# A change to a kernel

A Trainium2 kernel in Tile. Each change is traced through the code before it is run; then its result is given, and at the end why.

## The inputs

From the reference program:

~~~python
kernel_name = 'mk_adj_resnorm_d4_adj_128_c7d676'
~~~

The reference program's inputs, by name, type and shape:

~~~text
x: float32 [2708, 128]
adj: float32 [2708, 2708]
L0_gnn_W: float32 [128, 128]
L0_gnn_a: float32 [256, 1]
L1_gnn_W: float32 [128, 128]
L1_gnn_b: float32 [128]
L2_gnn_W: float32 [128, 128]
L2_gnn_a: float32 [64]
L3_gnn_msg_w: float32 [128, 256]
L3_gnn_msg_b: float32 [128]
L3_gnn_upd_w: float32 [128, 256]
L3_gnn_upd_b: float32 [128]
L3_gnn_ln_w: float32 [128]
L3_gnn_ln_b: float32 [128]
~~~

## The kernel

This version passes the check below. Parts that the changes do not touch are left out, as marked.

~~~python
from contextlib import ExitStack
import concourse.bass as bass
import concourse.tile as tile
from concourse import mybir
from concourse._compat import with_exitstack
from concourse.masks import make_identity
F32 = mybir.dt.float32
BF16 = mybir.dt.bfloat16
U16 = mybir.dt.uint16
FP8 = mybir.dt.float8e5
I32 = mybir.dt.int32
U32 = mybir.dt.uint32
AF = mybir.ActivationFunctionType
ALU = mybir.AluOpType
AX = mybir.AxisListType
PSUM = bass.MemoryType.PSUM
DRAM = bass.MemoryType.DRAM
P = 128
BANK = 512
# ... lines 20 to 25 left out
SLOTS = 24
CAPS = (21, 13, 12, 11, 11, 10, 10, 9, 9, 9, 8, 8, 8, 7, 7, 6, 6, 6, 5, 5, 4, 2)
TABLE = (("kk", 32), ("lane", 128), ("part", 1), ("lt", 128), ("ident", 128))
def table():
    import numpy as np
    p = np.arange(P)[:, None]
    cols = {
        "kk": np.broadcast_to(np.arange(32), (P, 32)),
        "lane": np.broadcast_to(np.arange(P), (P, P)),
        "part": p,
        "lt": p < np.arange(P),
        "ident": p == np.arange(P),
    }
    return np.concatenate([cols[n].astype(np.float32) for n, _ in TABLE], axis=1)
@with_exitstack
def sparse_path(
    ctx: ExitStack,
    tc: tile.TileContext,
    x: bass.AP,
    adj: bass.AP,
    adjT: bass.AP,
    w0: bass.AP,
    a0: bass.AP,
    w1T: bass.AP,
    b1: bass.AP,
    w2: bass.AP,
    a2: bass.AP,
    msgT: bass.AP,
    msg_b: bass.AP,
    updT: bass.AP,
    upd_b: bass.AP,
    ln_w: bass.AP,
    ln_b: bass.AP,
# ... lines 59 to 64 stand in the diff
):
    nc = tc.nc
    N, D = x.shape
    NB = -(-N // P)
    NF = N // P
    NP = NB * P
# ... lines 71 to 79 stand in the diff
        return slice(b * P, (b + 1) * P)
    const = ctx.enter_context(tc.tile_pool(name="s_const", bufs=1))
    small = ctx.enter_context(tc.tile_pool(name="s_small", bufs=3))
    dram = ctx.enter_context(tc.tile_pool(name="s_dram", bufs=1, space=DRAM))
    W_ = 2 * D + 2 * HEADS + 2
    XD = const.tile([P, NB, W_], F32, name="XD")
    X = XD[:, :, :D]
    XP = XD[:, :, D : W_ - 2]
    H = XP[:, :, :D]
    DD = XD[:, :, W_ - 2 :]
    nc.gpsimd.memset(X[:, NF:, :], 0.0)
    for k in (slice(0, NF // 2), slice(NF // 2, NF)):
# ... lines 92 to 94 left out
    nc.sync.dma_start(X[: rows(NF), NF, :], x[NF * P :, :])
    TAB = const.tile([P, sum(w for _, w in TABLE)], F32, name="TAB")
    nc.scalar.dma_start(TAB, consts)
    part, at = {}, 0
    for name, w in TABLE:
        part[name] = TAB[:, at : at + w]
        at += w
    ident = part["ident"]
    def load_row(q, t, src):
        q.dma_start(t, src.partition_broadcast(P))
# ... lines 105 to 119 left out
    for h in range(HEADS):
        k = slice(h * HD, (h + 1) * HD)
# ... lines 122 to 132 left out
    for i, src in enumerate((msg_b, msg_b, upd_b)):
        nc.gpsimd.dma_start(BIAS[:1, i * D : (i + 1) * D], src.partition_broadcast(1))
# ... lines 135 to 139 left out
    nc.gpsimd.tensor_copy(LT, part["lt"])
    ONES = const.tile([P, P], F32, name="ONES")
    nc.vector.memset(ONES, 1.0)
    LANE = const.tile([P, P], BF16, name="LANE")
    nc.gpsimd.tensor_copy(LANE, part["lane"])
    SUM = const.tile([P, NB], F32, name="SUM")
    HALF = const.tile([P, NB], F32, name="HALF")
    nc.gpsimd.memset(HALF, -0.5)
    FL = const.tile([P, 8], F32, name="FL")
    nc.gpsimd.memset(FL, 0.0)
    V = const.tile([P, NB, SLOTS], F32, name="V")
    nc.gpsimd.memset(V, 0.0)
    LIDX = const.tile([P, NB, SLOTS], U32, name="LIDX")
    PERM = const.tile([P, NB], U32, name="PERM")
    PERMF = const.tile([P, NB], F32, name="PERMF")
    RANK = const.tile([P, NB], U32, name="RANK")
    V_, S_, T_, G_ = nc.vector, nc.scalar, nc.tensor, nc.gpsimd
    newest = {}
    def pinned(i):
        e = i.ins.engine
        if e in newest:
            tc.add_manual_dep(
                i.ins, newest[e].name,
                mybir.DependencyInfo(mybir.DependencyClass.NoSync, mybir.DependencyReason.DATA),
                reason="order",
            )
        newest[e] = i.ins
        return i
    def rsqrt(dst, v, shape, tag, keep=lambda i: i):
        y = small.tile(shape, F32, name=f"rs_y{tag}")
        t = small.tile(shape, F32, name=f"rs_t{tag}")
# ... lines 171 to 173 left out
        for step in range(3):
            keep(nc.vector.scalar_tensor_tensor(t, y, -0.5, y, ALU.mult, ALU.mult))
            keep(nc.vector.tensor_tensor(t, t, v, ALU.mult))
            to = dst if step == 2 else y
            keep(nc.vector.scalar_tensor_tensor(to, t, 1.5, y, ALU.add, ALU.mult))
    def norm_sums(bs):
        n = len(bs)
        mean = small.tile([P, n], F32, name=f"ln_a{n}")
        low = small.tile([P, n], F32, name=f"ln_b{n}")
        var = small.tile([P, n], F32, name=f"ln_v{n}")
        rstd = small.tile([P, n], F32, name=f"ln_r{n}")
        away = small.tile([P, n], F32, name=f"ln_m{n}")
        pinned(G_.tensor_scalar(mean, SUM[:, bs[0] : bs[-1] + 1], -1.0 / D, None, ALU.mult))
        pinned(G_.tensor_scalar(low, mean, float(D) ** -0.5, None, ALU.mult))
        def squares():
            for i, b in enumerate(bs):
                junk = small.tile([P, D], F32, name="squares")
                pinned(S_.activation(
                    junk, X[:, b, :], AF.Square, bias=low[:, i : i + 1], scale=float(D) ** -0.5,
                    accum_out=var[:, i : i + 1],
                ))
            pinned(G_.tensor_scalar(var, var, LN_EPS, None, ALU.add))
            pinned(G_.tensor_tensor(rstd, var, HALF[:, :n], ALU.pow))
            pinned(G_.tensor_tensor(away, mean, rstd, ALU.mult))
        def norm():
            for i, b in enumerate(bs):
                pinned(S_.activation(
                    X[:, b, :], X[:, b, :], AF.Identity, bias=away[:, i : i + 1],
                    scale=rstd[:, i : i + 1],
                ))
        return squares, norm
    def groups(n):
        return [range(b, min(b + n, NB)) for b in range(0, NB, n)]
    def transposed(blocks, ps, name="tr_ps"):
        t = ps.tile([P, BANK], F32, name=name)
        for i, b in enumerate(blocks):
            nc.tensor.transpose(t[:, blk(i)], b, ident)
# ... lines 211 to 230 stand in the diff
        nc.vector.tensor_tensor(rest, src, dst[:, :, 0], ALU.subtract)
# ... lines 232 to 238 stand in the diff
        tc.tile_pool(name="s1_ps", bufs=2, space=PSUM) as ps,
        tc.tile_pool(name="s1_w", bufs=1, space=PSUM) as pw,
    ):
        TOP = one.tile([P, NB, NP], FP8, name="TOP")
        nc.vector.memset(TOP.bitcast(F32)[:, :, N // 4 :], 0.0)
        nc.vector.memset(TOP.bitcast(F32)[:, NF, : N // 4], 0.0)
        for bs in groups(4):
            for k in (bs[: NF - bs[0]], bs[NF - bs[0] :]):
                if len(k):
                    r = rows(k[0])
                    nc.sync.dma_start(
# ... lines 250 to 258 stand in the diff
            n = len(bs)
            g = slice(bs[0], bs[-1] + 1)
            xt = transposed([X[:, b, :] for b in bs], ps)
            t = ps.tile([P, 4, D], F32, name="hw_ps")
            for i, b in enumerate(bs):
                nc.tensor.matmul(t[:, i, :], xt[:, blk(i)], W0, start=True, stop=True)
            nc.scalar.copy(H[:, g, :], t[:, :n, :])
            for i, b in enumerate(bs):
                junk = sb.tile([P, D], F32, name="junk")
                nc.vector.scalar_tensor_tensor(
                    junk, t[:, i, :], 1.0, A1, ALU.mult, ALU.mult, accum_out=U[:, b : b + 1]
                )
            parts(UW[:, g, :], U[:, g], sb, n)
        def patterns(bs):
            for jb in bs:
                m = TOP[:, jb, :].bitcast(U16)[:, : N // 2]
                nc.vector.tensor_scalar(m, m, 0x2020, None, ALU.bitwise_and)
                for ib in range(NB):
                    nc.tensor.matmul(
                        ws[:, ib, :], TOP[:, jb, blk(ib)], UW[:, jb, :],
                        start=jb == 0 and ib == 0, stop=jb == NB - 1,
# ... lines 280 to 282 left out
        features(todo[0])
        for i, bs in enumerate(todo):
            if i + 1 < len(todo):
                features(todo[i + 1])
            patterns(bs)
        t = ps.tile([P, BANK], F32, name="tr_ps")
        nc.tensor.transpose(t[:, :P], W2[:, :D], ident)
        w2t = sb.tile([P, D], F32, name="w2t")
        nc.scalar.copy(w2t, t[:, :P])
        t = ps.tile([P, 4, D], F32, name="hw_ps")
        nc.tensor.matmul(t[:, 0, : 2 * HEADS], w2t, AJI, start=True, stop=True)
        nc.scalar.copy(W2[:, D:], t[:, 0, : 2 * HEADS])
# ... lines 295 to 297 left out
        nc.vector.tensor_reduce(e, ACC[:, :, 0:3], AX.X, ALU.add)
        nc.vector.scalar_tensor_tensor(e, e, ALPHA, e, ALU.mult, ALU.max)
        ends = one.tile([P, 2], F32, name="ends")
        nc.vector.tensor_reduce(ends[:, 0:1], e, AX.X, ALU.max)
        nc.vector.tensor_reduce(ends[:, 1:2], e, AX.X, ALU.min)
        nc.vector.tensor_scalar(ends[:, 1:2], ends[:, 1:2], -1.0, None, ALU.mult)
        t = ps.tile([P, BANK], F32, name="tr_ps")
        nc.tensor.transpose(t[:2, :P], ends, ident)
        top = one.tile([2, 1], F32, name="top")
        nc.vector.tensor_reduce(top, t[:2, :P], AX.X, ALU.max)
        two = one.tile([2, 2], F32, name="two")
        nc.vector.tensor_scalar(two, ident[:2, :2], top, None, ALU.mult)
        t = ps.tile([P, 4, D], F32, name="hw_ps")[:, 0, :2]
        nc.tensor.matmul(t, ONES[:2, :], two, start=True, stop=True)
        neg = one.tile([P, 2], F32, name="neg")
        nc.vector.tensor_scalar(neg, t, -1.0, None, ALU.mult)
        nc.scalar.activation(f, e, AF.Exp, bias=neg[:, 0:1])
        parts(F4, f, one, NB)
        span = one.tile([P, 2], F32, name="span")
        nc.vector.tensor_tensor(span[:, 0:1], neg[:, 0:1], neg[:, 1:2], ALU.add)
        nc.vector.tensor_scalar(FL[:, 0:1], span[:, 0:1], -60.0, None, ALU.is_lt)
        nc.vector.tensor_tensor(span[:, 1:2], neg[:, 0:1], neg[:, 1:2], ALU.min)
# ... lines 320 to 326 stand in the diff
            t = room[i][:, at[i] : at[i] + words]
            at[i] += words
            return t if dtype == F32 else t.bitcast(dtype)[:, :n]
        def table_of(t, k):
            return t.rearrange("p (b k) -> p b k", k=k)
        def compare(t, shape, a, b):
            nc.vector.tensor_tensor(
                t, a.unsqueeze(2).to_broadcast(shape), b.unsqueeze(1).to_broadcast(shape),
                ALU.is_equal,
            )
        deg = space(0, NB, F32)
        nc.vector.tensor_scalar(deg, ACC[:, :, 3], K - 1.0, 0.0, ALU.min, ALU.max)
        shape = [P, NB, K]
        oh = table_of(space(0, NB * K, BF16), K)
        compare(oh, shape, deg, part["kk"])
        before = table_of(space(0, (NB + 1) * K, BF16), K)
# ... lines 343 to 345 left out
        longer = [space(0, 2 * K, F32) for _ in range(2)]
# ... lines 347 to 349 left out
        for i, s in enumerate((1, 2, 4, 8, 16)):
# ... lines 351 to 354 left out
        t = ps.tile([P, BANK], F32, name="q_ps")[:, :K]
        nc.tensor.matmul(t, ONES, longer[1][:, :K], start=True, stop=False)
        nc.tensor.matmul(t, LT, all_, start=False, stop=True)
        base = space(0, K, F32)
        nc.vector.tensor_copy(base, t)
        place = table_of(space(0, NB * K, F32), K)
        nc.vector.tensor_tensor(
            place, before[:, :NB, :], base.unsqueeze(1).to_broadcast(shape), ALU.add
# ... lines 363 to 365 left out
        nc.vector.tensor_reduce(rank, place, AX.X, ALU.add)
        ri = space(0, NB, F32).bitcast(I32)
        nc.vector.tensor_copy(ri, rank)
        nc.vector.tensor_copy(RANK, rank)
        hi = space(0, NB, F32).bitcast(I32)
        nc.vector.tensor_scalar(hi, ri, 7, None, ALU.logical_shift_right)
        nc.vector.tensor_scalar(ri, ri, P - 1, None, ALU.bitwise_and)
        hif = space(0, NB, F32)
        nc.vector.tensor_copy(hif, hi)
        lof = space(0, NB, F32)
        nc.vector.tensor_copy(lof, ri)
        A = table_of(space(1, NB * P, BF16), P)
        for b in range(NB):
            nc.vector.tensor_scalar(A[:, b, :], LANE, lof[:, b : b + 1], None, ALU.is_equal)
        shape = [P, NB, NB]
        on = table_of(space(1, NB * NB, BF16), NB)
        compare(on, shape, hif, part["kk"][:, :NB])
        B = space(1, 2 * NB * NB, BF16).rearrange("p (b a k) -> p b a k", a=2, k=NB)
        nc.vector.tensor_tensor(
            B[:, :, 0, :], on, part["kk"][:, :NB].unsqueeze(2).to_broadcast(shape), ALU.mult
        )
        nc.vector.tensor_scalar(B[:, :, 1, :], on, part["part"], None, ALU.mult)
        t = ps.tile([P, BANK], F32, name="q_ps")[:, : 2 * NB]
        for b in range(NB):
            nc.tensor.matmul(
                t, A[:, b, :], B[:, b, :, :].rearrange("p a b -> p (a b)"),
                start=b == 0, stop=b == NB - 1,
            )
# ... lines 394 to 420 stand in the diff
        def firsts(bs):
            g = slice(bs[0], bs[-1] + 1)
            j = small.tile([P, NB], F32, name="jf")[:, g]
            up = small.tile([P, NB], F32, name="up")[:, g]
# ... lines 425 to 435 stand in the diff
                pinned(nc.vector.max(V[:, b, 0:8], t))
                yield 1.0
            else:
                c = junk.tile([P, 16 * 8], F32, name="cand")[:, : 8 * pieces]
                for k in range(pieces):
                    at = slice((N - 1) * k // pieces, (N - 1) * (k + 1) // pieces)
                    pinned(nc.vector.max(c[:, 8 * k : 8 * k + 8], t[:, at]))
                for k in range(rounds):
                    o = V[:, b, 8 * k : 8 * k + 8]
                    pinned(nc.vector.max(o, c))
                    if k < rounds - 1:
                        pinned(nc.vector.match_replace(c, o, c, -1.0))
                yield 1.0 + 0.1 * rounds
# ... lines 449 to 465 stand in the diff
        tc.tile_pool(name="l_z", bufs=1, space=PSUM) as pz,
        tc.tile_pool(name="l_t", bufs=2, space=PSUM) as pt,
    ):
        short = junk.tile([P, BANK], F32, name="short")
        nc.gpsimd.memset(short, 0.0)
        signs = [junk.tile([P, 3 * BANK], BF16, name=f"sign{i}") for i in range(2)]
        passes = entries(nat, junk)
        due = [0.0]
        def search(n):
            due[0] += n
            while due[0] > 0.0:
                done = next(passes, None)
                if done is None:
                    break
                due[0] -= done
        def scaled(jb):
            pinned(S_.activation(H[:, jb, :], H[:, jb, :], AF.Copy, scale=f[:, jb : jb + 1]))
        def finish(layer, bs, sT):
            n = len(bs)
            g = slice(bs[0], bs[-1] + 1)
            o = pt.tile([P, BANK], F32, name="o_ps")
            for j in range(n):
                pinned(T_.transpose(o[:, blk(j)], sT[:, blk(j)], ident))
            yield
# ... lines 490 to 497 stand in the diff
                    X[:, b, :], y[:, j, :] if layer else o[:, blk(j)],
                    1.0 if layer else RZ[:, b : b + 1], X[:, b, :], ALU.mult, ALU.add,
                    accum_out=SUM[:, b : b + 1],
                ))
            squares, norm = norm_sums(bs)
            yield
            yield
            squares()
            yield
            yield
            norm()
            yield
            o = pt.tile([P, BANK], F32, name="o_ps")
            for j, b in enumerate(bs):
                pinned(T_.transpose(o[:, blk(j)], X[:, b, :], ident))
            yield
            xt = small.tile([P, BANK], F32, name="xt")
            pinned(S_.copy(xt[:, : n * P], o[:, : n * P]))
            yield
            if layer:
                K = D + 2 * HEADS
                ts = []
                for k in range(0, n, 2):
                    m = min(2, n - k)
                    t = pt.tile([P, BANK], F32, name="q_ps")[:, : 2 * K]
                    ts.append((k, m, t.rearrange("p (b k) -> p b k", k=K)))
                    for i in range(m):
                        pinned(T_.matmul(
                            ts[-1][2][:, i, :], xt[:, blk(k + i)], W2, start=True, stop=True
                        ))
                yield
                for k, m, t in ts:
                    b = bs[0] + k
# ... lines 531 to 537 stand in the diff
                for b in bs:
                    i = G_.indirect_dma_start(
                        TS, bass.IndirectOffsetOnAxis(ap=RANK[:, b : b + 1], axis=0),
                        XD[:, b, :], None,
                    )
                    tc.declare_no_dep(i.ins, group="TS", reason="each row has a place of its own")
                    tc.add_to_no_dep_group("TS", i.ins)
            else:
                t = pt.tile([P, BANK], F32, name="q_ps").rearrange("p (b k) -> p b k", k=D)
                for i in range(n):
# ... lines 548 to 596 stand in the diff
            def step():
                for s in list(drain):
# ... lines 599 to 667 stand in the diff
                sums = RZ[:, g]
                nb = len(blocks)
                pinned(V_.tensor_copy(CNT[:, g], z[:, :nb, 3]))
                pinned(V_.tensor_reduce(sums, z[:, :nb, 0:3], AX.X, ALU.add))
# ... lines 672 to 689 stand in the diff
    OWN = late.tile([P, NB, W_], F32, name="OWN")
    X3 = late.tile([P, NB, D], F32, name="X3")
    with (
        tc.tile_pool(name="l2", bufs=1) as one,
        tc.tile_pool(name="l2b", bufs=2) as sb,
        tc.tile_pool(name="l2_ps", bufs=2, space=PSUM) as ps,
    ):
        sets = (range(0, 6), range(6, 12), range(12, 18), range(18, NB))
        gas = {}
        for k, bs in enumerate(sets):
            ga = gas[k] = one.tile([P, len(bs), D + HEADS], F32, name=f"ga{k}")
            for i, b in enumerate(bs):
                pinned(G_.indirect_dma_start(
                    ga[:, i, :], None, TA, bass.IndirectOffsetOnAxis(ap=LIDX[:, b, 0:1], axis=0)
                ))
        for k, bs in enumerate(sets):
# ... lines 706 to 716 left out
        pinned(V_.tensor_tensor(
            up, j, PERMF.unsqueeze(2).to_broadcast([P, NB, SLOTS - 1]), ALU.is_ge
# ... lines 719 to 722 left out
        pinned(V_.tensor_scalar(C, ident, 1.0 / D, None, ALU.subtract))
        t = ps.tile([P, BANK], F32, name="tr_ps")
        pinned(T_.matmul(t[:, :D], C, WD, start=True, stop=True))
        pinned(S_.copy(WC, t[:, :D]))
        AM = one.tile([P, NB, 2], F32, name="AM")
        pinned(V_.tensor_scalar(AM[:, :, 1], V[:, :, 0], 1.0, MASK, ALU.subtract, ALU.mult))
        E = one.tile([P, NB, 2, HEADS], F32, name="E")
        mid = [None] * len(sets)
        def scaled_scores(k, i):
            g = slice(sets[k][0], sets[k][-1] + 1)
            e = E[:, g, i, :]
            pinned(V_.scalar_tensor_tensor(
                e, e, HSCALE, AM[:, g, i].unsqueeze(2).to_broadcast([P, len(sets[k]), HEADS]),
                ALU.mult, ALU.add,
            ))
        def own_scores(k):
            g = slice(sets[k][0], sets[k][-1] + 1)
# ... lines 740 to 745 left out
        def shares(k):
            n = len(sets[k])
            g = slice(sets[k][0], sets[k][-1] + 1)
# ... lines 749 to 753 left out
            pinned(V_.tensor_tensor(
                e, e, top.unsqueeze(2).to_broadcast([P, n, 2, HEADS]), ALU.subtract
            ))
            p = sb.tile([P, 6, 2, HEADS], F32, name="p", bufs=3)[:, :n]
            pinned(S_.activation(p, e, AF.Exp))
# ... lines 759 to 761 left out
        def rows2(k):
            bs = sets[k]
            n = len(bs)
            g = slice(bs[0], bs[-1] + 1)
# ... lines 766 to 771 left out
            pinned(V_.tensor_tensor(
                vh, vh, top.unsqueeze(3).to_broadcast([P, n, HEADS, HD]), ALU.mult
# ... lines 774 to 776 left out
            for lo in range(0, n, 4):
                some = bs[lo : lo + 4]
                t = ps.tile([P, BANK], F32, name="tr_ps")
                for i, b in enumerate(some):
                    pinned(T_.transpose(t[:, blk(i)], XO[:, b, :], ident))
                ts.append((lo, len(some), t))
            t = sb.tile([P, 4, 6], F32, name="sums", bufs=4)[:, :, :n]
            pinned(V_.tensor_reduce(t[:, 0], XO[:, g], AX.X, ALU.add))
# ... lines 785 to 787 left out
        def squares(k):
            bs = sets[k]
            ts, t = mid[k]
            for i, b in enumerate(bs):
                junk = small.tile([P, D], F32, name="squares")
                pinned(S_.activation(
                    junk, XO[:, b, :], AF.Square, bias=t[:, 1, i : i + 1], scale=float(D) ** -0.5,
# ... lines 795 to 797 left out
            for lo, m, tr in ts:
                xt = small.tile([P, BANK], F32, name="xt")
                pinned(S_.copy(xt[:, : m * P], tr[:, : m * P]))
                z = ps.tile([P, 4, D], F32, name="d_ps", bufs=4)
                for i in range(m):
                    pinned(T_.matmul(z[:, i, :], xt[:, blk(i)], WC, start=True, stop=True))
                zs.append((lo, m, z))
            mid[k] = zs, t
        def roots(k):
# ... lines 807 to 809 left out
            rsqrt(t[:, 3], t[:, 2], [P, n], f"2_{n}", pinned)
            pinned(V_.tensor_tensor(t[:, 0], t[:, 0], t[:, 3], ALU.mult))
        def rows3(k):
# ... lines 813 to 815 left out
            for lo, m, z in zs:
                for i in range(m):
                    pinned(S_.activation(
                        yd[:, lo + i, :], z[:, i, :], AF.Copy, scale=t[:, 3, lo + i : lo + i + 1]
                    ))
            for i, b in enumerate(bs):
                i = G_.indirect_dma_start(
                    TD, bass.IndirectOffsetOnAxis(ap=PERM[:, b : b + 1], axis=0), yd[:, i, :], None
# ... lines 824 to 826 left out
        def norm3(k):
            zs, t = mid[k]
            for i, b in enumerate(sets[k]):
                pinned(S_.activation(
                    X3[:, b, :], XO[:, b, :], AF.Identity, bias=t[:, 0, i : i + 1],
                    scale=t[:, 3, i : i + 1],
                ))
        last = len(sets) - 1
# ... lines 835 to 850 left out
    SETS = ((0, 4), (4, 8), (8, 12), (12, 16), (16, 19), (19, 22))
    with (
        tc.tile_pool(name="l3", bufs=1) as one,
        tc.tile_pool(name="l3_g", bufs=4) as gp,
        tc.tile_pool(name="l3_w", bufs=2) as wp,
        tc.tile_pool(name="l3_o", bufs=3) as op,
        tc.tile_pool(name="l3_s", bufs=3) as sb,
        tc.tile_pool(name="l3_ps", bufs=2, space=PSUM) as ps,
    ):
# ... lines 860 to 897 left out
        def product(t, parts):
            for n, (a, b) in enumerate(parts):
                pinned(T_.matmul(t, a, b, start=n == 0, stop=n == len(parts) - 1))
# ... lines 901 to 955 left out
        def norms(i):
            lo, hi = SETS[i]
# ... lines 958 to 983 left out
        def stores(k):
            while ready and ready[0][0] <= k:
                _, b, h = ready.pop(0)
# ... lines 987 to 1014 left out
def general_path(
# ... lines 1016 to 1033 left out
):
    nc = tc.nc
    N, D = x.shape
    NB = -(-N // P)
    NF = N // P
    NC = -(-N // BANK)
    HD = D // HEADS
    HSCALE = float(HD) ** -0.5
    def rows(b):
        return min(P, N - b * P)
    def cols(c):
        return slice(c * BANK, min(N, (c + 1) * BANK))
    const = ctx.enter_context(tc.tile_pool(name="const", bufs=1))
    small = ctx.enter_context(tc.tile_pool(name="small", bufs=4))
    dram = ctx.enter_context(tc.tile_pool(name="scratch", bufs=1, space=DRAM))
    ident = const.tile([P, P], F32, name="ident")
    make_identity(nc, ident)
    X = const.tile([P, NB, D], F32, name="X")
    XT = const.tile([P, N], F32, name="XT")
    H = const.tile([P, NB, D], F32, name="H")
# ... lines 1054 to 1117 left out
    def project(b, w, ps, name="pj_ps"):
# ... lines 1119 to 1147 left out
    with (
        tc.tile_pool(name="l0a", bufs=1) as sb,
        tc.tile_pool(name="l0a_ps", bufs=2, space=PSUM) as ps,
# ... lines 1151 to 1162 left out
    with (
        tc.tile_pool(name="l0b", bufs=3) as sb,
        tc.tile_pool(name="l0b_ps", bufs=1, space=PSUM) as ps,
    ):
        acc = ps.tile([2, NC * BANK], F32, name="e_ps")
# ... lines 1168 to 1187 left out
    with (
        tc.tile_pool(name="l0c_e", bufs=1) as eb,
        tc.tile_pool(name="l0c", bufs=2) as sb,
        tc.tile_pool(name="l0c_t", bufs=3, space=PSUM) as ps,
        tc.tile_pool(name="l0c_o", bufs=2, space=PSUM) as pso,
    ):
# ... lines 1194 to 1197 left out
        for b in range(NB):
# ... lines 1199 to 1217 left out
            pt = sb.tile([P, NB, P], F32, name="pt")
# ... lines 1219 to 1231 left out
    dinv = const.tile([P, NB], F32, name="dinv")
    with (
        tc.tile_pool(name="l1", bufs=3) as sb,
        tc.tile_pool(name="l1s", bufs=1) as one,
    ):
        d1 = one.tile([P, NB], F32, name="d1")
# ... lines 1238 to 1242 left out
        with tc.tile_pool(name="l1a_ps", bufs=2, space=PSUM) as ps:
# ... lines 1244 to 1252 left out
        with tc.tile_pool(name="l1b_ps", bufs=1, space=PSUM) as ps:
            acc = ps.tile([P, NC * BANK], F32, name="c_ps")
# ... lines 1255 to 1265 left out
        with tc.tile_pool(name="l1c_ps", bufs=4, space=PSUM) as ps:
# ... lines 1267 to 1278 left out
    with (
        tc.tile_pool(name="l2_one", bufs=1) as one,
        tc.tile_pool(name="l2", bufs=2) as sb,
    ):
        sj = one.tile([P, HEADS, N], F32, name="sj")
        si = one.tile([P, NB, HEADS], F32, name="si")
        with (
            tc.tile_pool(name="l2a", bufs=1) as pre,
            tc.tile_pool(name="l2a_ps", bufs=2, space=PSUM) as ps,
# ... lines 1288 to 1314 left out
        with (
            tc.tile_pool(name="l2_t", bufs=3, space=PSUM) as ps,
            tc.tile_pool(name="l2_o", bufs=2, space=PSUM) as pso,
        ):
            for b in range(NB):
                r = rows(b)
                a = sb.tile([P, N], F32, name="a")
                nc.sync.dma_start(a[:r], adj[b * P : b * P + r, :])
                nc.vector.tensor_scalar(a[:r], a[:r], 1.0, MASK, ALU.subtract, ALU.mult)
                for h in range(HEADS):
# ... lines 1325 to 1328 left out
                    top = small.tile([P, 1], F32, name="top")
# ... lines 1330 to 1334 left out
                    total = small.tile([P, 1], F32, name="total")
# ... lines 1336 to 1338 left out
                    pt = sb.tile([P, NB, P], F32, name="pt")
                    transpose_weights(pt, p, r, ps)
                    k2 = slice(h * HD, (h + 1) * HD)
                    o = pso.tile([P, HD], F32, name="o")
                    for k in range(NB):
                        nc.tensor.matmul(
                            o[:r], pt[: rows(k), k, :r], H[: rows(k), k, k2],
# ... lines 1346 to 1353 left out
    d_rows = dram.tile([D, N], F32, name="d_rows")
    with (
        tc.tile_pool(name="l3_one", bufs=1) as one,
    ):
        S = H
        agg = one.tile([P, NB, D], F32, name="agg")
        with (
            tc.tile_pool(name="l3a", bufs=1) as pre,
            tc.tile_pool(name="l3a_ps", bufs=2, space=PSUM) as ps,
        ):
# ... lines 1364 to 1367 left out
            for b in range(NB):
                r = rows(b)
                t = project(b, MA, ps)
                nc.vector.tensor_tensor(S[:r, b, :], t[:r], MSG_B[:r], ALU.add)
        per = -(-NB // 3)
        with (
            tc.tile_pool(name="l3_adj", bufs=1) as ab,
            tc.tile_pool(name="l3_d", bufs=2) as db,
            tc.tile_pool(name="l3_m", bufs=3) as mb,
        ):
            for b0 in range(0, NB, per):
                bs = range(b0, min(b0 + per, NB))
                res = {}
                for b in bs:
                    res[b] = ab.tile([P, N], F32, name=f"adj{b}", tag=f"adj{b - b0}")
                    nc.sync.dma_start(res[b][: rows(b)], adj[b * P : b * P + rows(b), :])
                for d in range(D):
                    row = db.tile([P, N], F32, name="row")
                    nc.sync.dma_start(row, d_rows[d, :].partition_broadcast(P))
                    for b in bs:
                        r = rows(b)
                        m = mb.tile([P, N], F32, name="m")
                        nc.scalar.activation(m[:r], row[:r], AF.Gelu, bias=S[:r, b, d : d + 1])
# ... lines 1391 to 1394 left out
        with (
            tc.tile_pool(name="l3b", bufs=1) as sb,
            tc.tile_pool(name="l3b_ps", bufs=2, space=PSUM) as ps,
        ):
            aggT = sb.tile([P, N], F32, name="aggT")
            transpose_blocks(aggT, agg, ps)
            for b in range(NB):
                r = rows(b)
# ... lines 1403 to 1405 left out
                y = small.tile([P, D], F32, name="y")
# ... lines 1407 to 1411 left out
            for b in range(NB):
                r = rows(b)
                y = small.tile([P, D], F32, name="y")
# ... lines 1415 to 1420 left out
    if NF < NB:
        nc.sync.dma_start(out[NF * P :, :], X[: rows(NF), NF, :])
def off_diagonal(a):
    n = len(a)
    return a.reshape(-1)[1:].reshape(n - 1, n + 1)[:, :-1].reshape(n, n - 1)
def kernel(**inputs):
    import numpy as np
    import concourse.bacc as bacc
    from concourse.bass_utils import run_bass_kernel_spmd
    g = {k: np.asarray(v) for k, v in inputs.items()}
    laid = {
        "x": g["x"],
        "adj": g["adj"],
        "adjT": g["adj"].T,
        "w0": g["L0_gnn_W"],
        "a0": g["L0_gnn_a"],
        "w1T": g["L1_gnn_W"].T,
        "b1": g["L1_gnn_b"],
        "w2": g["L2_gnn_W"],
        "a2": g["L2_gnn_a"].reshape(-1, 1),
        "msgT": g["L3_gnn_msg_w"].T,
        "msg_b": g["L3_gnn_msg_b"],
        "updT": g["L3_gnn_upd_w"].T,
# ... lines 1444 to 1452 stand in the diff
    arrays, args = {}, []
    for name, a in laid.items():
        a = np.ascontiguousarray(a)
        arrays[f"in_{name}"] = a
        args.append(
            nc.dram_tensor(f"in_{name}", a.shape, mybir.dt.from_np(a.dtype), kind="ExternalInput").ap()
        )
    out = nc.dram_tensor("out_x", g["x"].shape, F32, kind="ExternalOutput").ap()
    with tile.TileContext(nc) as tc:
        with tc.tile_pool(name="keep", bufs=1) as keep:
            flag = keep.tile([1, 1], I32, name="flag")
# ... lines 1464 to 1469 stand in the diff
~~~

## The check

Each version is built for the chip and then run in the instruction-level simulator with its race detector on. The run must end, and the outputs must be finite and agree with the reference within bounds. A version can fail by a data race, a semaphore race, a deadlock, NaN or inf, wrong values, a read of memory that it has not written, or a refusal by the build. The simulator fills memory that was never written with NaN and refuses most reads of bytes that still belong to an earlier tile. Tile gives a tile its slot at its first write; tiles of one tag take their slots in the order in which the code first writes them, while other ready work may be reordered; a deadlock over slots is found when the kernel is built.

## Change 1, to the kernel above

~~~diff
--- before.py
+++ after.py
@@ -59,6 +59,8 @@
     adjo: bass.AP,
     diag: bass.AP,
     high: bass.AP,
+    adjL: bass.AP,
+    adjR: bass.AP,
     consts: bass.AP,
     out: bass.AP,
     flag: bass.AP,
@@ -71,9 +73,9 @@
     NC = -(-N // BANK)
     HD = D // HEADS
     HSCALE = float(HD) ** -0.5
-    RESIDENT = 4
     HALVES = (range(0, 3), range(3, NC))
-    FIRST = HALVES[0][-1] * BANK + BANK
+    SIDES = (adjL, adjR)
+    BUFFERS = 10
     def rows(b):
         return min(P, N - b * P)
     def blk(b):
@@ -211,20 +213,18 @@
         xt = small.tile([P, BANK], F32, name="xt")
         nc.scalar.copy(xt[:, : len(blocks) * P], t[:, : len(blocks) * P])
         return xt
+    stage = ExitStack()
+    lists = stage.enter_context(tc.tile_pool(name="s_lists", bufs=1))
+    BACK = lists.tile([P, NB, P], BF16, name="BACK")
+    BLOCK = lists.tile([P, NB, NB], BF16, name="BLOCK")
     HAVE = const.tile([P, NB], F32, name="HAVE")
     CNT = const.tile([P, NB], F32, name="CNT")
-    stage = ExitStack()
-    lists = stage.enter_context(tc.tile_pool(name="s_lists", bufs=1))
-    held = stage.enter_context(tc.tile_pool(name="s_held", bufs=1))
-    S = lists.tile([P, NP], F32, name="S")
-    nc.gpsimd.memset(S[:, N:], 0.0)
     ACC = lists.tile([P, NB, 4], F32, name="ACC")
     UW = lists.tile([P, NB, 4], BF16, name="UW")
     nc.vector.memset(UW[:, :, 3:4], 1.0)
     F4 = lists.tile([P, NB, 4], BF16, name="F4")
     nc.vector.memset(F4[:, :, 3:4], 1.0)
     f = lists.tile([P, NB], F32, name="f")
-    resident = {}
     def parts(dst, src, pool, n):
         rest = pool.tile([P, n], F32, name=f"rest{n}")
         nc.vector.tensor_copy(dst[:, :, 0], src)
@@ -232,7 +232,7 @@
         nc.vector.tensor_copy(dst[:, :, 1], rest)
         nc.vector.tensor_tensor(rest, rest, dst[:, :, 1], ALU.subtract)
         nc.vector.tensor_copy(dst[:, :, 2], rest)
-    incoming = stage.enter_context(tc.tile_pool(name="l_at", bufs=4))
+    incoming = stage.enter_context(tc.tile_pool(name="l_at", bufs=BUFFERS))
     with (
         tc.tile_pool(name="s1", bufs=1) as one,
         tc.tile_pool(name="s1b", bufs=2) as sb,
@@ -250,9 +250,6 @@
                         TOP[:r, k[0] : k[-1] + 1, :N],
                         high[k[0] * P : k[-1] * P + r, :].rearrange("(b p) n -> p b n", p=r),
                     )
-        for jb in range(RESIDENT):
-            a = resident[jb] = held.tile([P, N], F32, name=f"held{jb}")
-            nc.sync.dma_start(a[:, :FIRST], adjT[jb * P : (jb + 1) * P, :FIRST])
         U = one.tile([P, NB], F32, name="U")
         ws = pw.tile([P, NB, 4], F32, name="w_ps")
         def features(bs):
@@ -320,7 +317,7 @@
         nc.vector.tensor_scalar(FL[:, 1:2], span[:, 1:2], -1e6, None, ALU.is_lt)
     def order(ps, nat):
         K = 32
-        room = [nat.tile([P, N - 1], F32, name="nat") for _ in range(2)]
+        room = [nat.tile([P, N], F32, name="nat") for _ in range(2)]
         at = [0, 0]
         def space(i, n, dtype):
             words = n if dtype != BF16 else -(-n // 2)
@@ -394,27 +391,42 @@
         nc.vector.tensor_scalar(PERMF, t[:, :NB], float(P), None, ALU.mult)
         nc.vector.tensor_tensor(PERMF, PERMF, t[:, NB:], ALU.add)
         nc.vector.tensor_copy(PERM, PERMF)
+        nc.vector.tensor_copy(ri, PERMF)
+        nc.vector.tensor_scalar(hi, ri, 7, None, ALU.logical_shift_right)
+        nc.vector.tensor_scalar(ri, ri, P - 1, None, ALU.bitwise_and)
+        nc.vector.tensor_copy(hif, hi)
+        nc.vector.tensor_copy(lof, ri)
+        for b in range(NB):
+            nc.vector.tensor_scalar(BACK[:, b, :], LANE, lof[:, b : b + 1], None, ALU.is_equal)
+        compare(BLOCK, shape, hif, part["kk"][:, :NB])
         self1 = space(0, NB, F32)
         nc.vector.tensor_scalar(self1, DG, 0.0, None, ALU.is_gt)
         nc.vector.tensor_tensor(DD[:, :, 1], ACC[:, :, 3], self1, ALU.subtract)
         nc.vector.tensor_copy(DD[:, :, 0], DG)
-    def degrees(ps, dinv, bs):
-        n = len(bs)
-        t = ps.tile([P, BANK], F32, name="q_ps")[:, : 2 * n].rearrange("p (b k) -> p b k", k=2)
-        for i, b in enumerate(bs):
-            pinned(T_.matmul(t[:, i, :], S[:, blk(b)], ONES[:, :2], start=True, stop=True))
-        def rest():
-            d1 = small.tile([P, n], F32, name=f"d1{n}")
-            pinned(V_.tensor_scalar(d1, t[:, :, 0], 1.0, 1e-30, ALU.add, ALU.max))
-            pinned(G_.tensor_tensor(dinv[:, bs[0] : bs[-1] + 1], d1, HALF[:, :n], ALU.pow))
-        return rest
+    def in_order_of_rows(ps, dst, src):
+        s3 = small.tile([P, NB, 3], BF16, name="back3")
+        parts(s3, src, small, NB)
+        B = lists.tile([P, NB, 3, NB], BF16, name="back_b")
+        for i in range(3):
+            pinned(V_.tensor_tensor(
+                B[:, :, i, :], BLOCK, s3[:, :, i].unsqueeze(2).to_broadcast([P, NB, NB]), ALU.mult
+            ))
+        t = ps.tile([P, BANK], F32, name="q_ps")[:, : 3 * NB]
+        for b in range(NB):
+            pinned(T_.matmul(
+                t, BACK[:, b, :], B[:, b, :, :].rearrange("p a b -> p (a b)"),
+                start=b == 0, stop=b == NB - 1,
+            ))
+        pinned(V_.tensor_reduce(dst, t.rearrange("p (a b) -> p b a", b=NB), AX.X, ALU.add))
+    NAT = 4
+    SD = lists.tile([P, NB], F32, name="SD")
     IX = const.tile([P, NB, SLOTS], U32, name="IX")
     nc.gpsimd.memset(IX, 0)
     def entries(nat, junk):
         tiles = {}
         def load(b):
             if b < NB:
-                t = tiles[b] = nat.tile([P, N - 1], F32, name="nat")
+                t = tiles[b] = nat.tile([P, N], F32, name="nat")
                 pinned(nc.gpsimd.indirect_dma_start(
                     t, None, adjo, bass.IndirectOffsetOnAxis(ap=PERM[:, b : b + 1], axis=0)
                 ))
@@ -425,11 +437,12 @@
             pinned(V_.tensor_copy(j, IX[:, g, 0]))
             pinned(V_.tensor_tensor(up, j, PERMF[:, g], ALU.is_ge))
             pinned(V_.tensor_tensor(LIDX[:, g, 0], j, up, ALU.add))
-        for b in range(3):
+        for b in range(NAT):
             load(b)
         yield 0.0
         for b in range(NB):
-            t = tiles.pop(b)
+            whole = tiles.pop(b)
+            t = whole[:, : N - 1]
             rounds = -(-CAPS[b] // 8)
             pieces = (1, 8, 16)[rounds - 1]
             if pieces == 1:
@@ -449,17 +462,24 @@
             for k in range(rounds):
                 s = slice(8 * k, 8 * k + 8)
                 pinned(nc.vector.max_index(IX[:, b, s], V[:, b, s], t))
+                if not k:
+                    d = SD[:, b : b + 1]
+                    pinned(V_.tensor_reduce(d, V[:, b, : 8 * rounds], AX.X, ALU.add))
+                    pinned(V_.tensor_tensor(d, d, whole[:, N - 1 :], ALU.add))
                 if k == rounds - 1:
-                    load(b + 3)
+                    load(b + NAT)
                     if b == 15 or b == NB - 1:
                         firsts(range(0 if b == 15 else 16, b + 1))
                 yield 1.0
     dinv = lists.tile([P, NB], F32, name="dinv")
+    DS = lists.tile([P, NB], F32, name="DS")
+    TH = dram.tile([NP, D], F32, name="TH")
+    HS = lists.tile([P, NB, D], F32, name="HS")
     TA = dram.tile([NP, D + HEADS], F32, name="TA")
     TS = dram.tile([NP, W_], F32, name="TS")
     H2 = lists.tile([P, NB, D], F32, name="H2")
     with (
-        tc.tile_pool(name="l_nat", bufs=3) as nat,
+        tc.tile_pool(name="l_nat", bufs=NAT) as nat,
         tc.tile_pool(name="l_junk", bufs=1) as junk,
         tc.tile_pool(name="l_s", bufs=2) as sb,
         tc.tile_pool(name="l_acc", bufs=3, space=PSUM) as pa,
@@ -490,8 +510,13 @@
             if layer:
                 y = sb.tile([P, 4, D], F32, name="y1")
                 for j, b in enumerate(bs):
+                    pinned(V_.scalar_tensor_tensor(
+                        y[:, j, :], H2[:, b, :], dinv[:, b : b + 1], o[:, blk(j)],
+                        ALU.mult, ALU.add,
+                    ))
+                for j, b in enumerate(bs):
                     pinned(S_.activation(
-                        y[:, j, :], o[:, blk(j)], AF.Relu, scale=dinv[:, b : b + 1]
+                        y[:, j, :], y[:, j, :], AF.Relu, scale=dinv[:, b : b + 1]
                     ))
             for j, b in enumerate(bs):
                 pinned(V_.scalar_tensor_tensor(
@@ -531,7 +556,7 @@
                     pinned(S_.copy(XP[:, b : b + m, :], t[:, :m, :]))
                 yield
                 yield
-                nc.sync.dma_start(
+                nc.scalar.dma_start(
                     TA[bs[0] * P : (bs[-1] + 1) * P, :].rearrange("(b p) c -> p b c", p=P),
                     XP[:, g, : D + HEADS],
                 )
@@ -548,49 +573,53 @@
                     pinned(T_.matmul(t[:, i, :], ONES, B1, start=True, stop=False))
                     pinned(T_.matmul(t[:, i, :], xt[:, blk(i)], W1, start=False, stop=True))
                 yield
-                for i, b in enumerate(bs):
-                    pinned(S_.activation(
-                        H2[:, b, :], t[:, i, :], AF.Copy, scale=dinv[:, b : b + 1]
+                pinned(S_.copy(H2[:, g, :], t[:, :n, :]))
+                nc.scalar.dma_start(
+                    TH[bs[0] * P : (bs[-1] + 1) * P, :].rearrange("(b p) d -> p b d", p=P),
+                    H2[:, g, :],
+                )
+            yield
+        passes4 = [(layer, h) for layer in range(2) for h in range(2)]
+        loaded, done = [], [0]
+        def load_ahead(limit=4 * NB):
+            while len(loaded) < min(limit, 4 * NB, done[0] + BUFFERS):
+                (layer, h), jb = passes4[len(loaded) // NB], len(loaded) % NB
+                w = SIDES[h].shape[1]
+                a = incoming.tile([P, 3 * BANK], F32, name="ah")[:, :w]
+                loaded.append(a)
+                if layer:
+                    pinned(G_.indirect_dma_start(
+                        a, None, SIDES[h], bass.IndirectOffsetOnAxis(ap=PERM[:, jb : jb + 1], axis=0)
                     ))
-            yield
+                else:
+                    nc.sync.dma_start(a, SIDES[h][blk(jb), :])
         def half_of(layer, h, weights, each, end, later):
             half = HALVES[h]
             lo, hi = half[0] * BANK, min(N, (half[-1] + 1) * BANK)
             acc = [pa.tile([P, BANK], F32, name="acc") for _ in half]
-            streamed = [jb for jb in range(NB) if jb not in resident]
-            turn = streamed + sorted(resident) if h else sorted(resident) + streamed
-            def product(n, jb, a, i):
-                k = slice((half[i] * BANK) - lo, min(N, (half[i] + 1) * BANK) - lo)
-                w = k.stop - k.start
-                own = layer == 1 and jb in range(half[i] * 4, half[i] * 4 + 4)
+            base = (2 * layer + h) * NB
+            def product(n, a, i):
+                w = min(BANK, hi - lo - i * BANK)
                 pinned(T_.matmul(
-                    acc[i][:, :w], weights[: rows(jb), jb, :], a[: rows(jb), k],
-                    start=n == 0, stop=n == NB - 1 and not own,
+                    acc[i][:, :w], weights[:, n, :], a[:, i * BANK : i * BANK + w],
+                    start=n == 0, stop=n == NB - 1,
                 ))
-                if own:
-                    k = blk(jb - half[i] * 4)
-                    pinned(T_.matmul(
-                        acc[i][:, k.start : min(k.stop, w)], weights[: rows(jb), jb, :],
-                        ident[: rows(jb), : rows(jb)], start=False, stop=n == NB - 1,
-                    ))
             steps = [(2 + 5 * i, finish(*args)) for i, args in enumerate(later)]
             last = []
-            for n, jb in enumerate(turn):
+            for n in range(NB):
                 now = [s for k, s in steps if k <= n]
                 for s in now:
                     next(s, None)
-                r = rows(jb)
-                if jb in resident:
-                    a = resident[jb][:, lo:hi]
+                a = loaded[base + n]
+                if n < NB - (5 if h else 1):
+                    for i in range(len(half)):
+                        product(n, a, i)
                 else:
-                    a = incoming.tile([P, 3 * BANK], F32, name="ah")[:, : hi - lo]
-                    nc.sync.dma_start(a[:r], adjT[jb * P : jb * P + r, lo:hi])
-                if n < NB - (RESIDENT if h else 1):
-                    for i in range(len(half)):
-                        product(n, jb, a, i)
-                else:
-                    last.append((n, jb, a))
-                each(n, jb, a, lo, hi)
+                    last.append((n, a))
+                each(n, a, lo, hi)
+                if not last:
+                    done[0] = base + n + 1
+                    load_ahead(base + n + 9)
                 for s in now:
                     next(s, None)
             ends, drain = [], []
@@ -599,69 +628,55 @@
                     if next(s, 0) == 0 or next(s, 0) == 0:
                         drain.remove(s)
             for i, c in enumerate(half):
-                for n, jb, a in last:
-                    product(n, jb, a, i)
+                for n, a in last:
+                    product(n, a, i)
                 w = min(N, (c + 1) * BANK) - c * BANK
                 sT = short if w < BANK else sb.tile([P, BANK], F32, name="sT", bufs=3)
                 pinned(S_.copy(sT[:, :w], acc[i][:, :w]))
                 ends.append((layer, range(c * 4, min(NB, c * 4 + 4)), sT))
-                if h and layer:
+                if i == 0:
+                    end()
+                if h:
                     step()
                     drain.append(finish(*ends[-1]))
-            end()
+            done[0] = base + NB
+            load_ahead(base + NB + 8)
             while drain:
                 step()
-            return ends
+                if not layer:
+                    search(0.5)
+            return [] if h else ends
         RZ = lists.tile([P, NB], F32, name="RZ")
         later = []
         for jb in range(2):
             scaled(jb)
+        load_ahead()
         for h, half in enumerate(HALVES):
             blocks = range(half[0] * 4, min(NB, half[-1] * 4 + 4))
             z = pz.tile([P, 12, 4], F32, name="z")
-            behind, more = [], []
+            behind = []
             def pattern(z=z, blocks=blocks, behind=behind):
-                n, jb, m = behind.pop()
-                r = rows(jb)
+                n, m = behind.pop()
                 for i in range(len(blocks)):
                     pinned(T_.matmul(
-                        z[:, i, :], m[:r, blk(i)], F4[:r, jb, :],
+                        z[:, i, :], m[:, blk(i)], F4[:, n, :],
                         start=n == 0 and i == 0, stop=n == NB - 1, skip_group_check=True,
                     ))
-            def each0(n, jb, a, lo, hi, h=h, behind=behind, pattern=pattern, more=more):
-                r = rows(jb)
-                if h == 0 and jb + 2 < NB:
-                    scaled(jb + 2)
+            def each0(n, a, lo, hi, h=h, behind=behind, pattern=pattern):
+                if h == 0 and n + 2 < NB:
+                    scaled(n + 2)
                 m = signs[n % 2]
                 if h and n < 2:
                     nc.gpsimd.memset(m[:, hi - lo :], 0.0)
-                pinned(S_.activation(m[:r, : hi - lo], a[:r], AF.Sign))
+                pinned(S_.activation(m[:, : hi - lo], a, AF.Sign))
                 if behind:
                     pattern()
-                behind.append((n, jb, m))
+                behind.append((n, m))
                 if h == 0 and n == 0:
                     order(pt, nat)
                     next(passes)
-                if jb not in resident:
-                    first = jb == RESIDENT
-                    s = resident[0][:r, lo:hi] if first else S[:r, lo:hi]
-                    pinned(V_.tensor_tensor(S[:r, lo:hi], s, a[:r], ALU.add))
-                if h == 0 and n in (9, 11, 13, 15):
-                    b = (n - 9) // 2
-                    nc.sync.dma_start(
-                        resident[b][:, FIRST:], adjT[b * P : (b + 1) * P, FIRST:]
-                    )
-                b = {9: 1, 13: 2, 17: 3}.get(n, 0) if h == 0 else jb if jb in resident else 0
-                if b:
-                    pinned(V_.tensor_tensor(
-                        S[:, lo:hi], S[:, lo:hi], resident[b][:, lo:hi], ALU.add
-                    ))
-                if h == 1 and n == 3:
-                    more.append(degrees(pt, dinv, range(0, HALVES[1][0] * 4)))
-                if h == 1 and n == 4:
-                    more.pop()()
-                if h or n >= 12:
-                    search(0.62)
+                if h or n >= 9:
+                    search(0.85 if h else 1.0)
             def end0(z=z, blocks=blocks, pattern=pattern):
                 pattern()
                 g = slice(blocks[0], blocks[-1] + 1)
@@ -672,18 +687,41 @@
                 pinned(V_.tensor_scalar(sums, sums, 1e-30, None, ALU.max))
                 pinned(V_.reciprocal(sums, sums))
             later = half_of(0, h, H, each0, end0, later)
+        def given(bs):
+            g = slice(bs[0], bs[-1] + 1)
+            pinned(V_.tensor_scalar(SD[:, g], SD[:, g], 1.0, 1e-30, ALU.add, ALU.max))
+            pinned(G_.tensor_tensor(DS[:, g], SD[:, g], HALF[:, : len(bs)], ALU.pow))
+        def features(k):
+            pinned(G_.indirect_dma_start(
+                HS[:, k, :], None, TH, bass.IndirectOffsetOnAxis(ap=PERM[:, k : k + 1], axis=0)
+            ))
+        def weights(k):
+            pinned(S_.activation(HS[:, k, :], HS[:, k, :], AF.Copy, scale=DS[:, k : k + 1]))
+        EARLY = 10
+        given(range(EARLY))
+        for k in range(4):
+            features(k)
+        weights(0)
         for h, half in enumerate(HALVES):
-            more = []
-            def each1(n, jb, a, lo, hi, h=h, more=more):
-                if h == 0 and n == 2:
-                    more.append(degrees(pt, dinv, range(HALVES[1][0] * 4, NB)))
-                if h == 0 and n == 3:
-                    more.pop()()
-                search(0.87)
+            def each1(n, a, lo, hi, h=h):
+                if h:
+                    return
+                if n + 4 < NB:
+                    features(n + 4)
+                search(0.95)
+                k = n + 2
+                if EARLY <= k < NB and k % 2 == 0:
+                    given(range(k, k + 2))
+                if n + 1 < NB:
+                    weights(n + 1)
             def end1():
+                if later_half:
+                    return
                 for _ in passes:
                     pass
-            later = half_of(1, h, H2, each1, end1 if h else lambda: None, later)
+                in_order_of_rows(pt, dinv, DS)
+            later_half = h
+            later = half_of(1, h, HS, each1, end1, later)
     stage.close()
     TD = dram.tile([NP, D], F32, name="TD")
     late = ctx.enter_context(tc.tile_pool(name="late", bufs=1))
@@ -1444,9 +1482,14 @@
         "upd_b": g["L3_gnn_upd_b"],
         "ln_w": g["L3_gnn_ln_w"],
         "ln_b": g["L3_gnn_ln_b"],
-        "adjo": np.pad(off_diagonal(g["adj"]), ((0, -len(g["adj"]) % P), (0, 0))),
+        "adjo": np.pad(
+            np.concatenate([off_diagonal(g["adj"]), g["adj"].diagonal()[:, None]], 1),
+            ((0, -len(g["adj"]) % P), (0, 0)),
+        ),
         "diag": np.pad(g["adj"].diagonal(), (0, -len(g["adj"]) % P)).reshape(-1, P).T,
         "high": g["adj"].T.astype(mybir.dt.np(FP8)),
+        "adjL": np.pad(g["adj"].T[:, : 3 * BANK], ((0, -len(g["adj"]) % P), (0, 0))),
+        "adjR": np.pad(g["adj"].T[:, 3 * BANK :], ((0, -len(g["adj"]) % P), (0, 0))),
         "table": table(),
     }
     nc = bacc.Bacc("TRN2", target_bir_lowering=False, num_devices=1)
@@ -1464,6 +1507,6 @@
             sparse_path(tc, *args, out, flag)
             dense = nc.values_load(flag, min_val=0, max_val=1)
             with tc.If(dense > 0):
-                general_path(tc, *args[:-4], out)
+                general_path(tc, *args[:-6], out)
     r = run_bass_kernel_spmd(nc, [arrays], core_ids=[0])
     return r.results[0]["out_x"]
~~~

### Trace

1. Diff inventory.
   - Parameters `adjL`, `adjR`; `SIDES`, `BUFFERS = 10`.
   - `lists` gains BACK and BLOCK. `S`, `held` and `resident` go. `l_at` goes from 4 to 10 slots of 6144 B.
   - The prefetch into `held` goes.
   - `order` uses [P, N] "nat" tiles and fills BACK and BLOCK.
   - `degrees` is replaced by `in_order_of_rows` (tag "q_ps", tile "back_b"). `NAT = 4`; new tile SD.
   - `entries` loads N columns and writes `SD[:, b]`.
   - New DS, TH, HS; `l_nat` gets 4 slots.
   - `finish` adds `H2*dinv`, stores TH, and moves the TA store to the scalar queue.
   - `half_of` gets `load_ahead`, no `own` product, `end()` at i == 0, and draining for layer 0.
   - `each0` has new search credits. `given`, `features`, `weights` are new, and `each1` is rewritten.
   - Host arrays change; `args[:-6]`.

2. Sizes. `CAPS` and `SETS` give NB = 22 and NC = 6. The left side is 1536 columns and the right N-1536, at most 1280, so both fit "ah". Host rows are padded to NP, so full-partition products meet zero rows. Pad rows of H come from the zeroed X and F4 is finite, so 0 times finite stays 0. `args[:-6]` drops adjo, diag, high, adjL, adjR and table, as `[:-4]` dropped four.

3. Space. Removed: `held` about 43 KB, S 11 KB, four "ah" slots 24.6 KB. Added: 61.4 KB of "ah", BACK 5.6 KB, HS 11.3 KB, a nat slot near 10.8 KB, back_b 2.9 KB, BLOCK 1 KB. Net growth is near 15 KB. The constants' lines are partly left out, so an exact total cannot be formed; a rough sum lands a few KB below the roughly 208 KiB the Trainium skill's SBUF page calls usable. Nothing printed refutes the fit.

4. Are "ah" tiles always loaded before use? The first call makes 10. At n = 2 the limit is 11 and `done` is 3, so tile 10 takes tile 0's slot, whose matmuls and Sign are already emitted. With h = 1, `done` freezes at base+17 with base+25 loaded, which covers n = 21. After the half, `done = base+22` and the limit is base+30, so the next half starts with 8. Every slot wait points backward, hence no cycle here. Indices from 44 use PERM, complete since h = 0, n = 0.

5. nat slots: `order` takes two and `load(0..3)` four. `load(b + NAT)` follows both `max_index` and the SD add on tile b. With rounds = 1 the SD lines still stand before the load. Backward again.

6. Algebra. BACK times B sums over positions into `t[lane, a*22 + blk]`; reducing `p b a` over a gives dinv in row order. The operand is 66 columns, inside one bank. SD is the off-diagonal sum plus diagonal, and `given` adds 1. The removed `own` product is replaced by `H2*dinv + o`. All consistent, as is V's placement of PSUM reads (one PSUM input each).

7. PSUM: pa 3, pz 1, pt 2+2, total 8. In layer 0's new draining, each step makes two `next` calls; "o_ps" is written and read inside the pairs (1,2) and (7,8). The RZ reader in `finish` follows `end()` at i == 0. TH is complete after the drain, and `features` stands after it.

8. Is `SD[:, k:k+2]` written before `given(range(k, k + 2))` reads it? SD has no memset; its only writers besides `given` are the `V_.tensor_reduce(d, ...)` and the add in `entries`. Before `end1`'s `for _ in passes`, these are emitted only when `search` has enough credit. A generator item is emitted when total credit exceeds the cost of all earlier items.

9. Costs. CAPS: b = 0 has 3 rounds, 1.3+3 = 4.3. b = 1..9 have 2 rounds, 1.2+2 = 3.2 each, 28.8. b = 10..21 have 1 round, 1+1 = 2 each. For b ≥ 10, SD[b] is written in the item after the first yield, so it needs credit above 33.1 + 2(b-10) + 1. SD[9] needs above 4.3 + 25.6 + 1.2 = 31.1.

10. Credits of layer 0. h = 0: n = 9..21 at 1.0 gives 13. h = 1: 22 at 0.85 gives 18.7, total 31.7. The `while drain` loop adds 0.5 per step. `finish` with layer 0 has yields: transposes, two after `norm_sums`, two after `squares`, norm, transposes, xt, matmuls, final, so 10. The eleventh `next` ends it. The last generator is appended at i == 2 and untouched before the loop, so it needs 6 steps: 3.0. Total 34.7. `given(range(10))` needs above 31.1, so it is served.

11. Layer 1, h = 0: credit at n is 34.7 + 0.95(n+1), and b = k+1 = n+3.
   - n = 8: need 36.1, have 43.25.
   - n = 12: need 44.1, have 47.05.
   - n = 14, b = 17: need 48.1, have 48.95.
   - n = 16, k = 18, b = 19: need 52.1, have 50.85. Column 18 (50.1) is written, column 19 is not.
   - n = 18, k = 20: column 20 needs 54.1, have 52.75. Columns 20 and 21 are both unwritten.

12. Could another line rescue columns 19 to 21? `for _ in passes` sits in `end1`, called after the n loop, so after n = 16 and n = 18. `search` has no other caller in layer 1, and for h = 1 `each1` returns at once. A dependency is drawn only on accesses already traced, so the later reduce becomes a write after that read, never a producer. On every schedule `tensor_scalar(SD[:, 18:20], ...)` reads column 19 as never written. `pow` then feeds DS, `weights(19)` scales HS, and layer 1's products consume it.

13. Weighing. Slots, row order, loads and algebra hold. The space total stays slightly open. The certain fault is the read of SD column 19 before anything wrote it, met at n = 16 of layer 1's first half, then columns 20 and 21. Such memory holds NaN in the simulator; whether `max` with 1e-30 masks it affects only what follows. The forecast is a read of never-written memory, with NaN as the nearest alternative label.

Verdict before the run: it reads memory that it has not written, or goes out of bounds (chance of passing: 7 in 100).

### Result

The version read memory that it had not written, or went out of bounds.

~~~text
RuntimeError: Attempt to read data for sbuf tensor SD_872 (id: 85) accessed memory that's partially uninitialized
~~~

## Trying a fix

Steps 8 to 12 found it: `SD_872` in the message is SD, and "partially uninitialized" fits `given(range(18, 20))`, where column 18 is written and column 19 is not. A repair can tie `given` to written columns; doing so inside `given` covers every call.

~~~diff
--- before.py
+++ after.py
@@ -421,4 +421,5 @@
     NAT = 4
     SD = lists.tile([P, NB], F32, name="SD")
+    summed = [0]
     IX = const.tile([P, NB, SLOTS], U32, name="IX")
     nc.gpsimd.memset(IX, 0)
@@ -467,4 +468,5 @@
                     pinned(V_.tensor_reduce(d, V[:, b, : 8 * rounds], AX.X, ALU.add))
                     pinned(V_.tensor_tensor(d, d, whole[:, N - 1 :], ALU.add))
+                    summed[0] = b + 1
                 if k == rounds - 1:
                     load(b + NAT)
@@ -689,4 +691,6 @@
             later = half_of(0, h, H, each0, end0, later)
         def given(bs):
+            while summed[0] <= bs[-1]:
+                search(1.0)
             g = slice(bs[0], bs[-1] + 1)
             pinned(V_.tensor_scalar(SD[:, g], SD[:, g], 1.0, 1e-30, ALU.add, ALU.max))
~~~

`given` now emits search items until its last SD column has been written. By the trace's credits, n = 16 goes from 50.85 to 52.85, above 52.1, and n = 18 from 54.75 to 56.75, above 56.1. The loop ends because `entries` reaches every block, and the added slot waits still point backward. No tile grows. The risk is a hidden fault after that read: `in_order_of_rows`, the gathered layer 1 or its `finish`, none yet shown to run through. Chance of passing: 77 in 100.

The patched version passed the check.

The run confirms that the patched version meets the check; it was not run on a chip. The patch cures the fault: `given` now emits each column's sum before its read, whatever credit remains. It gives up a little of the even spreading of search work: by the printed credits, the added loop emits two items at n = 16 and two at n = 18. The call `given(range(EARLY))` is guarded too, although its credit already sufficed.

## Why change 1 failed

The rule comes from the simulator: a read such as that of `given`'s `tensor_scalar` may not include bytes that were never written. A loop index orders a read after a write only if the code has emitted that write by then, and `search` emits by credit. Before the change no such read existed: `degrees` took its sums from `S`, which `each0` filled without regard to credit.

By the code a chip would be harmed too (not run): `DS` for block 19 would come from leftover bytes, and `weights(19)` scales `HS` by it.

The trace in hindsight. Steps 8 to 12 decided it, and their numbers recount: 31.1 needed against 34.7 for `given(range(10))`, 48.1 against 48.95 at n = 14, 52.1 against 50.85 at n = 16, and 54.1 against 52.75 at n = 18.

Step 3's "a few KB below" rested on left-out lines. The first run settles that the build found space and no slot deadlock, as steps 4 and 5 argued for the slots. The passing run of the patched version adds that `load_ahead`, the row reordering and the TH round trip meet the check. Whether `max` would mask a NaN stays open.

To carry over. When a change makes a loop-indexed consumer read columns whose producers are emitted by a credit-driven generator, add up the credit at each consumer, the last ones included, against the cumulative cost of the items that come before the one that writes the column it reads.
